# A change to a kernel

A Trainium2 kernel in Tile for eight cores. Each change is traced through the code before it is run; then its result is given, and at the end why.

## The inputs

From the reference program:

~~~python
kernel_name = 'mk_seq_postln_d1_jaxref_r8_218c4b'
~~~

The reference program's inputs, by name, type and shape, before any split over the cores:

~~~text
L0_attn_x: bfloat16 [16, 256, 128]
L0_attn_ln0_w: bfloat16 [128]
L0_attn_ln0_b: bfloat16 [128]
L0_attn_ln1_w: bfloat16 [128]
L0_attn_ln1_b: bfloat16 [128]
L0_attn_ln2_w: bfloat16 [128]
L0_attn_ln2_b: bfloat16 [128]
L0_attn_time_decay: bfloat16 [128]
L0_attn_time_first: bfloat16 [128]
L0_attn_tmk: bfloat16 [128]
L0_attn_tmv: bfloat16 [128]
L0_attn_tmr: bfloat16 [128]
L0_attn_Wk: bfloat16 [128, 128]
L0_attn_Wv: bfloat16 [128, 128]
L0_attn_Wr: bfloat16 [128, 128]
L0_attn_Wo: bfloat16 [128, 128]
L0_attn_cmk: bfloat16 [128]
L0_attn_cmr: bfloat16 [128]
L0_attn_Wfk: bfloat16 [512, 128]
L0_attn_Wfr: bfloat16 [128, 128]
L0_attn_Wfv: bfloat16 [128, 512]
L0_ffn_Ws1: bfloat16 [128, 512]
L0_ffn_bs1: bfloat16 [512]
L0_ffn_Ws2: bfloat16 [256, 128]
L0_ffn_bs2: bfloat16 [128]
L0_ffn_We1: bfloat16 [12, 128, 768]
L0_ffn_be1: bfloat16 [12, 768]
L0_ffn_We2: bfloat16 [12, 384, 128]
L0_ffn_be2: bfloat16 [12, 128]
L0_ffn_Wr: bfloat16 [128, 12]
L0_ffn_br: bfloat16 [12]
~~~

## The kernel

This version passes the check below. Lines that stand in the diff are not repeated here, as marked.

~~~python
# ... lines 1 to 3 stand in the diff
from concourse.libnrt import get_dma_mask_from_physical, logical_to_physical_core_id
F32 = mybir.dt.float32
F32R = mybir.dt.float32r
# ... lines 7 to 18 stand in the diff
    nc = tc.nc
# ... lines 20 to 363 stand in the diff
~~~

## The check

Each version is built for the chip and then run in the instruction-level simulator with its race detector on. The run must end, and the outputs must be finite and agree with the reference within bounds. A version can fail by a data race, a semaphore race, a deadlock, NaN or inf, wrong values, a read of memory that it has not written, or a refusal by the build. The simulator fills memory that was never written with NaN and refuses most reads of bytes that still belong to an earlier tile. Tile gives a tile its slot at its first write; tiles of one tag take their slots in the order in which the code first writes them, while other ready work may be reordered; a deadlock over slots is found when the kernel is built.

## Change 1, to the kernel above

~~~diff
--- before.py
+++ after.py
@@ -1,3 +1,4 @@
+import contextlib
 import concourse.bass as bass
 from concourse import mybir
 from concourse.masks import make_identity
@@ -7,12 +8,11 @@
 BF16 = mybir.dt.bfloat16
 ALU = mybir.AluOpType
 AF = mybir.ActivationFunctionType
-AX = mybir.AxisListType
 ENG = mybir.EngineType
 E = 12
-HR = 384
 EPS = 1e-5
 T = 256
+GRP = 2
 def input_shard_spec():
     return {"L0_attn_x": (("core_a", "core_b", "hbm"), None, None)}
 def kernel(tc, ins, outs):
@@ -20,344 +20,393 @@
     A = lambda n: ins["L0_attn_" + n]
     M = lambda n: ins["L0_ffn_" + n]
     out = outs[0]
-    import contextlib
+    def nosync(later, earlier, why):
+        tc.add_manual_dep(later.ins, earlier.ins.name, mybir.DependencyInfo(mybir.DependencyClass.NoSync, mybir.DependencyReason.DATA), reason=why)
     with contextlib.ExitStack() as st:
         const = st.enter_context(tc.sbuf_pool(name="const", bufs=1))
-        wk = st.enter_context(tc.sbuf_pool(name="wk", bufs=2))
-        gp = st.enter_context(tc.sbuf_pool(name="gp", bufs=3))
+        gp = st.enter_context(tc.sbuf_pool(name="gp", bufs=4))
         dram = st.enter_context(tc.tile_pool(name="dram", bufs=1, space=bass.MemoryType.DRAM))
         ps = st.enter_context(tc.psum_pool(name="ps", bufs=1))
-        recv = const.tile([128, 7, 2, T], BF16, name="recv")
-        nc.gpsimd.memset(recv[:], 0.0)
+        sb = lambda name, shape, dt=F32: const.tile(shape, dt, name=name)
+        recv = [sb(f"recv{s}", [128, 7, T], BF16) for s in range(2)]
+        eps = sb("eps", [128, 1])
+        nc.vector.memset(eps[:], EPS)
+        mhalf = sb("mhalf", [128, 2])
+        nc.vector.memset(mhalf[:], -0.5)
+        c36 = sb("c36", [128, 1])
+        nc.vector.memset(c36[:], 36.0)
+        one = sb("one", [128, 1])
+        nc.vector.memset(one[:], 1.0)
+        warm = sb("warm", [128, 1])
+        nc.scalar.activation(out=warm[:], in_=eps[:], func=AF.Exp)
+        nc.scalar.activation(out=warm[:], in_=eps[:], func=AF.Ln)
         xt = []
         for s in range(2):
-            x = const.tile([128, 2, 128], BF16, name=f"x{s}")
-            nc.sync.dma_start(out=x[:], in_=A("x")[s].rearrange("(j p) c -> p j c", p=128))
+            x = sb(f"x{s}", [128, 2, 128], BF16)
+            nc.sync.dma_start(out=x[:], in_=A("x")[s].rearrange("(p j) c -> p j c", j=2))
             xt.append(x)
-        def bcast_row(name, ap, n, eng):
-            t = const.tile([128, n], BF16, name=name)
-            eng.dma_start(out=t[:], in_=ap[None, :].to_broadcast([128, n]))
-            return t
-        w0b = bcast_row("w0b", A("ln0_w"), 128, nc.scalar)
-        b0b = bcast_row("b0b", A("ln0_b"), 128, nc.scalar)
         def load(name, ap, shape, eng):
-            t = const.tile(shape, BF16, name=name)
+            t = sb(name, shape, BF16)
             eng.dma_start(out=t[:], in_=ap)
             return t
-        cols_names = ["ln1_w", "ln1_b", "tmk", "tmv", "tmr", "time_decay", "time_first", "ln2_w", "ln2_b", "cmk", "cmr"]
-        cols = const.tile([128, len(cols_names)], BF16, name="cols")
+        w0b = load("w0b", A("ln0_w")[None, :].to_broadcast([128, 128]), [128, 128], nc.scalar)
+        b0b = load("b0b", A("ln0_b")[None, :].to_broadcast([128, 128]), [128, 128], nc.scalar)
         Wk = load("Wk", A("Wk")[:, :], [128, 128], nc.sync)
         Wv = load("Wv", A("Wv")[:, :], [128, 128], nc.scalar)
-        Wr = load("Wr", A("Wr")[:, :], [128, 128], nc.sync)
-        for i, n in enumerate(cols_names[:7]):
+        Wr = load("Wr", A("Wr")[:, :], [128, 128], nc.scalar)
+        early = ["tmk", "ln1_w", "ln1_b", "time_decay", "time_first", "tmv", "tmr"]
+        late = ["ln2_w", "ln2_b", "cmk", "cmr"]
+        cols = sb("cols", [128, 11], BF16)
+        for i, n in enumerate(early):
             nc.sync.dma_start(out=cols[:, i : i + 1], in_=A(n)[:, None])
-        w127 = const.tile([E, 768], BF16, name="w127")
-        nc.gpsimd.dma_start(out=w127[:], in_=M("We1")[:, 127, :])
-        ws127 = const.tile([1, 512], BF16, name="ws127")
-        nc.gpsimd.dma_start(out=ws127[:], in_=M("Ws1")[127:128, :])
-        Wo = load("Wo", A("Wo")[:, :], [128, 128], nc.sync)
-        for i, n in enumerate(cols_names[7:]):
-            nc.sync.dma_start(out=cols[:, 7 + i : 8 + i], in_=A(n)[:, None])
-        Wfk = load("Wfk", A("Wfk").rearrange("(b p) c -> p b c", p=128), [128, 4, 128], nc.sync)
-        Wfr = load("Wfr", A("Wfr")[:, :], [128, 128], nc.sync)
-        Wfv = load("Wfv", A("Wfv")[:, :], [128, 512], nc.sync)
-        identf = const.tile([128, 128], F32, name="identf")
+        identf = sb("identf", [128, 128])
         make_identity(nc, identf[:])
-        ident = const.tile([128, 128], BF16, name="ident")
+        ident = sb("ident", [128, 128], BF16)
         nc.vector.tensor_copy(out=ident[:], in_=identf[:])
-        neg = const.tile([E, 768], BF16, name="neg")
-        nc.vector.tensor_scalar_mul(out=neg[:], in0=w127[:], scalar1=-1.0)
-        negs = const.tile([1, 512], BF16, name="negs")
-        nc.vector.tensor_scalar_mul(out=negs[:], in0=ws127[:], scalar1=-1.0)
-        dneg = dram.tile([E, 768], BF16, name="dneg")
-        dnegs = dram.tile([1, 512], BF16, name="dnegs")
-        nc.sync.dma_start(out=dneg[:], in_=neg[:])
-        nc.sync.dma_start(out=dnegs[:], in_=negs[:])
-        Wra = const.tile([128, E], BF16, name="Wra")
-        nc.sync.dma_start(out=Wra[:], in_=M("Wr")[:, :])
-        wrb = const.tile([128, E], BF16, name="wrb")
-        nc.sync.dma_start(out=wrb[:], in_=M("Wr")[127:128, :].to_broadcast([128, E]))
-        nc.vector.tensor_tensor(out=Wra[:], in0=Wra[:], in1=wrb[:], op=ALU.subtract)
-        nc.sync.dma_start(out=Wra[127:128, :], in_=M("br")[None, :])
-        Ws1 = const.tile([128, 512], BF16, name="Ws1")
-        nc.sync.dma_start(out=Ws1[:], in_=dnegs[:].to_broadcast([128, 512]))
-        nc.gpsimd.dma_start(out=Ws1[0:127, :], in_=M("Ws1")[0:127, :], accum_op=ALU.add)
-        nc.sync.dma_start(out=Ws1[127:128, :], in_=M("bs1")[None, :])
-        We1, We2 = [], []
-        Ws2 = load("Ws2", M("Ws2").rearrange("(b p) d -> p b d", p=128), [128, 2, 128], nc.sync)
-        b2 = const.tile([E + 1, 128], BF16, name="b2")
-        nc.sync.dma_start(out=b2[0:E, :], in_=M("be2")[:, :])
-        nc.sync.dma_start(out=b2[E : E + 1, :], in_=M("bs2")[None, :])
-        for e in range(E):
-            t = const.tile([128, 768], BF16, name=f"We1_{e}")
-            nc.sync.dma_start(out=t[:], in_=dneg[e : e + 1, :].to_broadcast([128, 768]))
-            nc.gpsimd.dma_start(out=t[0:127, :], in_=M("We1")[e, 0:127, :], accum_op=ALU.add)
-            nc.sync.dma_start(out=t[127:128, :], in_=M("be1")[e : e + 1, :])
-            We1.append(t)
-            We2.append(load(f"We2_{e}", M("We2")[e].rearrange("(b p) d -> p b d", p=128), [128, 3, 128], nc.sync))
-        colf = const.tile([128, 11], F32, name="colf")
-        C = {n: colf[:, i : i + 1] for i, n in enumerate(cols_names)}
-        nc.vector.tensor_copy(out=colf[:, 0:7], in_=cols[:, 0:7])
-        nc.vector.tensor_copy(out=colf[:, 7:11], in_=cols[:, 7:11])
-        om = const.tile([128, 11], F32, name="om")
-        nc.vector.tensor_scalar(out=om[:, 0:7], in0=cols[:, 0:7], scalar1=-1.0, scalar2=1.0, op0=ALU.mult, op1=ALU.add)
-        nc.vector.tensor_scalar(out=om[:, 7:11], in0=cols[:, 7:11], scalar1=-1.0, scalar2=1.0, op0=ALU.mult, op1=ALU.add)
-        OM = {n: om[:, i : i + 1] for i, n in enumerate(cols_names)}
-        wdec = const.tile([128, 1], F32, name="wdec")
+        for r in recv:
+            nc.gpsimd.memset(r[:], 0.0)
+        w127 = load("w127", M("We1")[:, 127, :], [E, 768], nc.gpsimd)
+        ws127 = load("ws127", M("Ws1")[127:128, :], [1, 512], nc.gpsimd)
+        colf = sb("colf", [128, 11])
+        om = sb("om", [128, 11])
+        C = {n: colf[:, i : i + 1] for i, n in enumerate(early + late)}
+        OM = {n: om[:, i : i + 1] for i, n in enumerate(early + late)}
+        def prep_cols(a, b):
+            nc.vector.tensor_copy(out=colf[:, a:b], in_=cols[:, a:b])
+            nc.vector.tensor_scalar(out=om[:, a:b], in0=cols[:, a:b], scalar1=-1.0, scalar2=1.0, op0=ALU.mult, op1=ALU.add)
+        prep_cols(0, 7)
+        wdec = sb("wdec", [128, 1])
         nc.scalar.activation(out=wdec[:], in_=C["time_decay"], func=AF.Exp)
         nc.vector.tensor_scalar_mul(out=wdec[:], in0=wdec[:], scalar1=-1.0)
-        mhalf = const.tile([128, 2], F32, name="mhalf")
-        nc.vector.memset(mhalf[:], -0.5)
-        pt1 = ps.tile([128, 3, 128], BF16, name="pt1", tag="mm", bufs=3)
-        for i, w in enumerate((Wk, Wv, Wr)):
-            nc.tensor.transpose(pt1[:, i, :], w[:], ident[:])
         AB = {}
-        for i, n in enumerate(("tmk", "tmv", "tmr")):
-            a = const.tile([128, 128], F32R, name=f"A_{n}")
-            b = const.tile([128, 128], F32R, name=f"B_{n}")
-            nc.scalar.activation(out=a[:], in_=pt1[:, i, :], func=AF.Copy, scale=C[n])
-            nc.scalar.activation(out=b[:], in_=pt1[:, i, :], func=AF.Copy, scale=OM[n])
+        for n, w in (("tmk", Wk), ("tmv", Wv), ("tmr", Wr)):
+            pt = ps.tile([128, 128], BF16, name="pw_" + n, tag="m", bufs=2)
+            nc.tensor.transpose(pt[:], w[:], ident[:])
+            a = sb(f"A_{n}", [128, 128], F32R)
+            b = sb(f"B_{n}", [128, 128], F32R)
+            nc.scalar.activation(out=a[:], in_=pt[:], func=AF.Copy, scale=C[n])
+            nc.scalar.activation(out=b[:], in_=pt[:], func=AF.Copy, scale=OM[n])
             AB[n] = (a, b)
-        pt2 = ps.tile([128, 6, 128], BF16, name="pt2", tag="mm", bufs=3)
-        for i in range(4):
-            nc.tensor.transpose(pt2[:, i, :], Wfv[:, i * 128 : (i + 1) * 128], ident[:])
-        nc.tensor.transpose(pt2[:, 4, :], Wo[:], ident[:])
-        nc.tensor.transpose(pt2[:, 5, :], Wfr[:], ident[:])
-        WT = const.tile([128, 5, 128], F32R, name="WT")
-        nc.scalar.activation(out=WT[:], in_=pt2[:, 0:5, :], func=AF.Copy, scale=0.5)
-        frA = const.tile([128, 128], F32R, name="frA")
-        frB = const.tile([128, 128], F32R, name="frB")
-        nc.scalar.activation(out=frA[:], in_=pt2[:, 5, :], func=AF.Copy, scale=C["cmr"])
-        nc.scalar.activation(out=frB[:], in_=pt2[:, 5, :], func=AF.Copy, scale=OM["cmr"])
-        pt3 = ps.tile([128, 4, 128], BF16, name="pt3", tag="mm", bufs=3)
-        for i in range(4):
-            nc.tensor.transpose(pt3[:, i, :], Wfk[:, i, :], ident[:])
-        fkA = const.tile([128, 4, 128], F32R, name="fkA")
-        fkB = const.tile([128, 4, 128], F32R, name="fkB")
-        nc.scalar.activation(out=fkA[:], in_=pt3[:], func=AF.Copy, scale=C["cmk"])
-        nc.scalar.activation(out=fkB[:], in_=pt3[:], func=AF.Copy, scale=OM["cmk"])
-        def ln_stats(src, tag):
-            s6 = wk.tile([128, 2, 6], F32, name="s6", tag="s6" + tag)
-            mv = wk.tile([128, 2, 2], F32, name="mv", tag="mv" + tag)
-            for j in range(2):
-                nc.vector.bn_stats(out=s6[:, j, :], in_=src[:, j, :])
-            for j in range(2):
-                nc.vector.bn_aggr(out=mv[:, j, :], in_=s6[:, j, :])
-            ve = wk.tile([128, 2], F32, name="ve", tag="ve" + tag)
-            nc.vector.tensor_scalar_add(out=ve[:], in0=mv[:, :, 1], scalar1=EPS)
-            r = wk.tile([128, 2], F32, name="r", tag="r" + tag)
-            nc.gpsimd.tensor_tensor(out=r[:], in0=ve[:], in1=mhalf[:], op=ALU.pow)
-            return mv, r
-        def normalize(dst, src, mv, r, eng, n=128):
-            for j in range(2):
-                eng.tensor_scalar(out=dst[:, j, 0:n], in0=src[:, j, 0:n], scalar1=mv[:, j, 0:1], scalar2=r[:, j : j + 1], op0=ALU.subtract, op1=ALU.mult)
-        def to_channels(hn, wname, bname):
-            pt = ps.tile([128, T], F32, name="pt", tag="mm", bufs=3)
-            for j in range(2):
-                nc.tensor.transpose(pt[:, j * 128 : (j + 1) * 128], hn[:, j, :], identf[:])
-            h = wk.tile([128, T + 2], F32R, name="h")
-            nc.vector.memset(h[:, 0:2].bitcast(F32), 0.0)
-            nc.scalar.activation(out=h[:, 2 : T + 2], in_=pt[:], func=AF.Identity, scale=C[wname], bias=C[bname])
-            return h
-        st_y = [None, None]
+        FF = {}
+        def prep_ffn():
+            Wo = load("Wo", A("Wo")[:, :], [128, 128], nc.sync)
+            for i, n in enumerate(late):
+                nc.sync.dma_start(out=cols[:, 7 + i : 8 + i], in_=A(n)[:, None])
+            Wfk = load("Wfk", A("Wfk").rearrange("(b p) c -> p b c", p=128), [128, 4, 128], nc.sync)
+            Wfr = load("Wfr", A("Wfr")[:, :], [128, 128], nc.sync)
+            Wfv = load("Wfv", A("Wfv")[:, :], [128, 512], nc.sync)
+            prep_cols(7, 11)
+            pt2 = ps.tile([128, 6, 128], BF16, name="pt2", tag="m", bufs=2)
+            nc.tensor.transpose(pt2[:, 4, :], Wo[:], ident[:])
+            for i in range(4):
+                nc.tensor.transpose(pt2[:, i, :], Wfv[:, i * 128 : (i + 1) * 128], ident[:])
+            nc.tensor.transpose(pt2[:, 5, :], Wfr[:], ident[:])
+            FF["WT"] = WT = sb("WT", [128, 5, 128], F32R)
+            nc.scalar.copy(out=WT[:], in_=pt2[:, 0:5, :])
+            FF["frA"] = frA = sb("frA", [128, 128], F32R)
+            FF["frB"] = frB = sb("frB", [128, 128], F32R)
+            nc.scalar.activation(out=frA[:], in_=pt2[:, 5, :], func=AF.Copy, scale=C["cmr"])
+            nc.scalar.activation(out=frB[:], in_=pt2[:, 5, :], func=AF.Copy, scale=OM["cmr"])
+            pt3 = ps.tile([128, 4, 128], BF16, name="pt3", tag="m", bufs=2)
+            for i in range(4):
+                nc.tensor.transpose(pt3[:, i, :], Wfk[:, i, :], ident[:])
+            FF["fkA"] = fkA = sb("fkA", [128, 4, 128], F32R)
+            FF["fkB"] = fkB = sb("fkB", [128, 4, 128], F32R)
+            nc.scalar.activation(out=fkA[:], in_=pt3[:], func=AF.Copy, scale=C["cmk"])
+            nc.scalar.activation(out=fkB[:], in_=pt3[:], func=AF.Copy, scale=OM["cmk"])
+        MW = {}
+        def prep_moe():
+            neg = sb("neg", [E, 768], BF16)
+            nc.gpsimd.tensor_scalar_mul(out=neg[:], in0=w127[:], scalar1=-1.0)
+            negs = sb("negs", [1, 512], BF16)
+            nc.gpsimd.tensor_scalar_mul(out=negs[:], in0=ws127[:], scalar1=-1.0)
+            dneg = dram.tile([E, 768], BF16, name="dneg")
+            dnegs = dram.tile([1, 512], BF16, name="dnegs")
+            nc.sync.dma_start(out=dneg[:], in_=neg[:])
+            nc.sync.dma_start(out=dnegs[:], in_=negs[:])
+            Ws1 = sb("Ws1", [128, 512], BF16)
+            nc.sync.dma_start(out=Ws1[0:127, :], in_=dnegs[:].to_broadcast([127, 512]))
+            nc.gpsimd.dma_start(out=Ws1[0:127, :], in_=M("Ws1")[0:127, :], accum_op=ALU.add)
+            nc.sync.dma_start(out=Ws1[127:128, :], in_=M("bs1")[None, :])
+            Wra = sb("Wra", [128, E], BF16)
+            nc.sync.dma_start(out=Wra[:], in_=M("Wr")[:, :])
+            wrb = load("wrb", M("Wr")[127:128, :].to_broadcast([128, E]), [128, E], nc.sync)
+            nc.gpsimd.tensor_tensor(out=Wra[:], in0=Wra[:], in1=wrb[:], op=ALU.subtract)
+            nc.sync.dma_start(out=Wra[127:128, :], in_=M("br")[None, :])
+            Ws2 = load("Ws2", M("Ws2").rearrange("(b p) d -> p b d", p=128), [128, 2, 128], nc.sync)
+            b2 = sb("b2", [E + 1, 128], BF16)
+            nc.sync.dma_start(out=b2[0:E, :], in_=M("be2")[:, :])
+            nc.sync.dma_start(out=b2[E : E + 1, :], in_=M("bs2")[None, :])
+            We1, We2 = [], []
+            for g in range(E // GRP):
+                e0, e1 = g * GRP, (g + 1) * GRP
+                t = sb(f"We1_{g}", [128, GRP, 768], BF16)
+                nc.sync.dma_start(out=t[0:127], in_=dneg[e0:e1, :][None].to_broadcast([127, GRP, 768]))
+                nc.gpsimd.dma_start(out=t[0:127], in_=M("We1")[e0:e1, 0:127, :].rearrange("e d h -> d e h"), accum_op=ALU.add)
+                nc.sync.dma_start(out=t[127:128], in_=M("be1")[e0:e1, :][None])
+                w = load(f"We2_{g}", M("We2")[e0:e1].rearrange("e (b p) d -> p (e b) d", p=128), [128, GRP * 3, 128], nc.sync)
+                for i in range(GRP):
+                    We1.append(t[:, i, :])
+                    We2.append(w[:, 3 * i : 3 * i + 3, :])
+            MW.update(Ws1=Ws1, Wra=Wra, Ws2=Ws2, b2=b2, We1=We1, We2=We2)
+        state = [None, None]
         def attn(s):
+            P = lambda name, shape, dt=F32: ps.tile(shape, dt, name=name, tag=("ga"[P0.pop(0)] if s == 0 else "m"), bufs=2)
+            P0 = [i % 2 for i in range(40)]
+            W = lambda name, shape, dt=F32: sb(f"{name}_{s}", shape, dt)
+            def ln_stats(src, id, act):
+                s6 = W("s6" + id, [128, 2, 6])
+                mv = W("mv" + id, [128, 2, 2])
+                for j in range(2):
+                    nc.vector.bn_stats(out=s6[:, j, :], in_=src[:, j, :])
+                for j in range(2):
+                    nc.vector.bn_aggr(out=mv[:, j, :], in_=s6[:, j, :])
+                r = W("r" + id, [128, 2])
+                if act:
+                    lv = W("lv" + id, [128, 2])
+                    nc.scalar.activation(out=lv[:], in_=mv[:, :, 1], func=AF.Ln, bias=eps[:])
+                    nc.scalar.activation(out=r[:], in_=lv[:], func=AF.Exp, scale=-0.5)
+                else:
+                    ve = W("ve" + id, [128, 2])
+                    nc.vector.tensor_scalar_add(out=ve[:], in0=mv[:, :, 1], scalar1=EPS)
+                    nc.gpsimd.tensor_tensor(out=r[:], in0=ve[:], in1=mhalf[:], op=ALU.pow)
+                return mv, r
+            def normalize(dst, src, mv, r, eng, n=128):
+                for j in range(2):
+                    eng.tensor_scalar(out=dst[:, j, 0:n], in0=src[:, j, 0:n], scalar1=mv[:, j, 0:1], scalar2=r[:, j : j + 1], op0=ALU.subtract, op1=ALU.mult)
+            def to_channels(hn, id, wname, bname):
+                pt = P("pt" + id, [128, 2, 128])
+                for j in range(2):
+                    nc.tensor.transpose(pt[:, j, :], hn[:, j, :], identf[:])
+                h = W("h" + id, [128, T + 2], F32R)
+                nc.vector.memset(h[:, 0:2].bitcast(F32), 0.0)
+                nc.scalar.activation(out=h[:, 2 : T + 2].rearrange("c (p j) -> c j p", j=2), in_=pt[:], func=AF.Identity, scale=C[wname], bias=C[bname])
+                return h
             x = xt[s]
-            mv0, r0 = ln_stats(x, "a")
-            x0 = wk.tile([128, 2, 128], F32, name="x0")
+            mv0, r0 = ln_stats(x, "0", True)
+            x0 = W("x0", [128, 2, 128])
             for j in range(2):
                 nc.vector.scalar_tensor_tensor(out=x0[:, j, :], in0=x[:, j, :], scalar=mv0[:, j, 0:1], in1=w0b[:], op0=ALU.subtract, op1=ALU.mult)
                 nc.vector.scalar_tensor_tensor(out=x0[:, j, :], in0=x0[:, j, :], scalar=r0[:, j : j + 1], in1=b0b[:], op0=ALU.mult, op1=ALU.add)
-            mv1, r1 = ln_stats(x0, "a")
-            hn = wk.tile([128, 2, 128], F32, name="hn")
+            mv1, r1 = ln_stats(x0, "1", True)
+            hn = W("hn", [128, 2, 128])
             normalize(hn, x0, mv1, r1, nc.vector)
-            h = to_channels(hn, "ln1_w", "ln1_b")
-            pk = ps.tile([128, T], F32, name="pk", tag="mm", bufs=3)
-            pvr = ps.tile([128, 2, T], F32, name="pvr", tag="mm", bufs=3)
+            h = to_channels(hn, "1", "ln1_w", "ln1_b")
+            pk = P("pk", [128, T])
+            pvr = P("pvr", [128, 2, T])
             for dst, n in ((pk[:], "tmk"), (pvr[:, 0, :], "tmv"), (pvr[:, 1, :], "tmr")):
                 a, b = AB[n]
                 nc.tensor.matmul(dst, lhsT=a[:], rhs=h[:, 2 : T + 2], start=True, stop=False)
                 nc.tensor.matmul(dst, lhsT=b[:], rhs=h[:, 1 : T + 1], start=False, stop=True)
-            pp = wk.tile([128, T + 1], F32, name="pp")
+            pp = W("pp", [128, T + 1])
             nc.vector.memset(pp[:, 0:1], -1e38)
             nc.vector.tensor_tensor_scan(out=pp[:, 1 : T + 1], data0=wdec[:, 0:1].to_broadcast([128, T]), data1=pk[:], initial=-1e38, op0=ALU.add, op1=ALU.max)
-            d = wk.tile([128, T], F32, name="d")
+            v = W("v", [128, T])
+            nc.scalar.copy(out=v[:], in_=pvr[:, 0, :])
+            er = W("er", [128, T])
+            nc.scalar.activation(out=er[:], in_=pvr[:, 1, :], func=AF.Relu, bias=c36[:])
+            nc.scalar.activation(out=er[:], in_=er[:], func=AF.Exp, scale=-1.0, bias=c36[:])
+            nc.gpsimd.tensor_scalar_add(out=er[:], in0=er[:], scalar1=1.0)
+            d = W("d", [128, T])
             nc.vector.tensor_tensor(out=d[:], in0=pk[:], in1=pp[:, 0:T], op=ALU.subtract)
-            q = wk.tile([128, 4, T], F32, name="q")
             wd, tf = wdec[:, 0:1], C["time_first"]
+            q = W("q", [128, 4, T])
             nc.vector.tensor_scalar(out=q[:, 0, :], in0=d[:], scalar1=wd, scalar2=0.0, op0=ALU.subtract, op1=ALU.min)
-            nc.vector.tensor_scalar(out=q[:, 2, :], in0=d[:], scalar1=wd, scalar2=0.0, op0=ALU.subtract, op1=ALU.max)
-            nc.vector.tensor_scalar(out=q[:, 1, :], in0=d[:], scalar1=tf, scalar2=0.0, op0=ALU.add, op1=ALU.min)
-            nc.vector.tensor_scalar(out=q[:, 3, :], in0=d[:], scalar1=tf, scalar2=0.0, op0=ALU.add, op1=ALU.max)
-            ex = wk.tile([128, 6, T], F32, name="ex")
-            nc.scalar.activation(out=ex[:, 1:4:2, :], in_=q[:, 0:2, :], func=AF.Exp)
-            xl = nc.scalar.activation(out=ex[:, 4:6, :], in_=q[:, 2:4, :], func=AF.Exp, scale=-1.0)
-            th = wk.tile([128, T], F32, name="th")
-            nc.scalar.activation(out=th[:], in_=pvr[:, 1, :], func=AF.Tanh, scale=0.5)
-            nc.vector.tensor_tensor(out=ex[:, 0:3:2, :], in0=ex[:, 1:4:2, :], in1=pvr[:, 0:1, :].to_broadcast([128, 2, T]), op=ALU.mult)
-            ab = wk.tile([128, 2, T + 1], F32, name="ab")
+            nc.gpsimd.tensor_scalar(out=q[:, 3, :], in0=d[:], scalar1=tf, scalar2=0.0, op0=ALU.add, op1=ALU.max)
+            nc.vector.tensor_scalar(out=q[:, 1, :], in0=d[:], scalar1=wd, scalar2=0.0, op0=ALU.subtract, op1=ALU.max)
+            nc.vector.tensor_scalar(out=q[:, 2, :], in0=d[:], scalar1=tf, scalar2=0.0, op0=ALU.add, op1=ALU.min)
+            ex = W("ex", [128, 4, T])
+            for i, sc in ((0, 1.0), (1, -1.0), (2, 1.0), (3, -1.0)):
+                nc.scalar.activation(out=ex[:, i, :], in_=q[:, i, :], func=AF.Exp, scale=sc)
+            ab = W("ab", [128, 2, T + 1])
             nc.vector.memset(ab[:, :, 0:1], 0.0)
-            for i in range(2):
-                nc.vector.tensor_tensor_scan(out=ab[:, i, 1 : T + 1], data0=ex[:, 4, :], data1=ex[:, i, :], initial=0.0, op0=ALU.mult, op1=ALU.add)
-            nd = wk.tile([128, 2, T], F32, name="nd")
-            nc.vector.tensor_tensor(out=nd[:], in0=ab[:, :, 0:T], in1=ex[:, 5:6, :].to_broadcast([128, 2, T]), op=ALU.mult)
-            nc.vector.tensor_tensor(out=nd[:], in0=nd[:], in1=ex[:, 2:4, :], op=ALU.add)
-            rec = wk.tile([128, T], F32, name="rec")
-            nc.vector.reciprocal(out=rec[:], in_=nd[:, 1, :])
-            nc.vector.scalar_tensor_tensor(out=nd[:, 0, :], in0=th[:], scalar=1.0, in1=nd[:, 0, :], op0=ALU.add, op1=ALU.mult)
-            sat = wk.tile([128, T], F32R, name="sat")
-            nc.vector.tensor_tensor(out=sat[:], in0=nd[:, 0, :], in1=rec[:], op=ALU.mult)
-            po = ps.tile([128, 2, 128], F32, name="po", tag="mm", bufs=3)
-            for j in range(2):
-                nc.tensor.matmul(po[:, j, :], lhsT=sat[:, j * 128 : (j + 1) * 128], rhs=WT[:, 4, :], start=True, stop=True)
-            x1 = wk.tile([128, 2, 128], F32, name="x1")
-            nc.vector.tensor_tensor(out=x1[:], in0=po[:], in1=x0[:], op=ALU.add)
-            xx = wk.tile([128, 2, 128], F32, name="xx")
-            nc.gpsimd.tensor_tensor(out=xx[:], in0=x1[:], in1=x[:], op=ALU.add)
-            mv2, r2 = ln_stats(x1, "a")
-            hn2 = wk.tile([128, 2, 128], F32, name="hn2")
+            ev = W("ev", [128, T])
+            nc.vector.tensor_tensor(out=ev[:], in0=ex[:, 0, :], in1=v[:], op=ALU.mult)
+            nc.vector.tensor_tensor_scan(out=ab[:, 1, 1 : T + 1], data0=ex[:, 1, :], data1=ex[:, 0, :], initial=0.0, op0=ALU.mult, op1=ALU.add)
+            e2v = W("e2v", [128, T])
+            nc.gpsimd.tensor_tensor(out=e2v[:], in0=ex[:, 2, :], in1=v[:], op=ALU.mult)
+            den = W("den", [128, T])
+            nc.vector.tensor_tensor(out=den[:], in0=ab[:, 1, 0:T], in1=ex[:, 3, :], op=ALU.mult)
+            nc.vector.tensor_tensor(out=den[:], in0=den[:], in1=ex[:, 2, :], op=ALU.add)
+            nc.vector.tensor_tensor(out=den[:], in0=den[:], in1=er[:], op=ALU.mult)
+            ld = W("ld", [128, T])
+            nc.scalar.activation(out=ld[:], in_=den[:], func=AF.Ln)
+            rec = W("rec", [128, T])
+            xl = nc.scalar.activation(out=rec[:], in_=ld[:], func=AF.Exp, scale=-1.0)
+            nc.vector.tensor_tensor_scan(out=ab[:, 0, 1 : T + 1], data0=ex[:, 1, :], data1=ev[:], initial=0.0, op0=ALU.mult, op1=ALU.add)
+            num = W("num", [128, T])
+            nc.vector.tensor_tensor(out=num[:], in0=ab[:, 0, 0:T], in1=ex[:, 3, :], op=ALU.mult)
+            nc.vector.tensor_tensor(out=num[:], in0=num[:], in1=e2v[:], op=ALU.add)
+            sat = W("sat", [128, 2, 128], F32R)
+            nc.vector.tensor_tensor(out=sat[:].rearrange("c j p -> c p j"), in0=num[:].rearrange("c (p j) -> c p j", j=2), in1=rec[:].rearrange("c (p j) -> c p j", j=2), op=ALU.mult)
+            if s == 0:
+                prep_ffn()
+            WT = FF["WT"]
+            x1 = P("x1", [128, 2, 128])
+            for j in range(2):
+                nc.tensor.matmul(x1[:, j, :], lhsT=identf[:], rhs=x0[:, j, :], start=j == 0, stop=False, skip_group_check=True)
+            for j in range(2):
+                nc.tensor.matmul(x1[:, j, :], lhsT=sat[:, j, :], rhs=WT[:, 4, :], start=False, stop=j == 1, skip_group_check=True)
+            mv2, r2 = ln_stats(x1, "2", s == 0)
+            hn2 = W("hn2", [128, 2, 128])
             normalize(hn2, x1, mv2, r2, nc.vector)
-            h2 = to_channels(hn2, "ln2_w", "ln2_b")
-            kf = wk.tile([128, 4, T], F32R, name="kf")
-            rl = wk.tile([128, 4, T], F32, name="rl")
+            xx = W("xx", [128, 2, 128])
+            nc.vector.tensor_tensor(out=xx[:], in0=x1[:], in1=x[:], op=ALU.add)
+            h2 = to_channels(hn2, "2", "ln2_w", "ln2_b")
+            jp = lambda ap: ap.rearrange("c (p j) -> c j p", j=2)
+            kf = W("kf", [128, 4, T], F32R)
+            rl = W("rl", [128, 4, T])
             for hb in range(2):
-                pf = ps.tile([128, 2, T], F32, name="pf", tag="mm", bufs=3)
+                pf = P(f"pf{hb}", [128, 2, T])
                 for i in range(2):
                     b = hb * 2 + i
-                    nc.tensor.matmul(pf[:, i, :], lhsT=fkA[:, b, :], rhs=h2[:, 2 : T + 2], start=True, stop=False)
-                    nc.tensor.matmul(pf[:, i, :], lhsT=fkB[:, b, :], rhs=h2[:, 1 : T + 1], start=False, stop=True)
+                    nc.tensor.matmul(pf[:, i, :], lhsT=FF["fkA"][:, b, :], rhs=jp(h2[:, 2 : T + 2]), start=True, stop=False)
+                    nc.tensor.matmul(pf[:, i, :], lhsT=FF["fkB"][:, b, :], rhs=jp(h2[:, 1 : T + 1]), start=False, stop=True)
                 nc.scalar.activation(out=rl[:, hb * 2 : hb * 2 + 2, :], in_=pf[:], func=AF.Relu)
                 nc.vector.tensor_tensor(out=kf[:, hb * 2 : hb * 2 + 2, :], in0=pf[:], in1=rl[:, hb * 2 : hb * 2 + 2, :], op=ALU.mult)
-            prr = ps.tile([128, 2, 128], F32, name="prr", tag="mm", bufs=3)
-            for j in range(2):
-                nc.tensor.matmul(prr[:, j, :], lhsT=h2[:, 2 + j * 128 : 2 + (j + 1) * 128], rhs=frA[:], start=True, stop=False)
-                nc.tensor.matmul(prr[:, j, :], lhsT=h2[:, 1 + j * 128 : 1 + (j + 1) * 128], rhs=frB[:], start=False, stop=True)
-            th2 = wk.tile([128, 2, 128], F32, name="th2")
-            nc.scalar.activation(out=th2[:], in_=prr[:], func=AF.Tanh, scale=0.5)
-            pkv = ps.tile([128, 2, 128], F32, name="pkv", tag="mm", bufs=3)
+            prr = P("prr", [128, 2, 128])
+            for j in range(2):
+                nc.tensor.matmul(prr[:, j, :], lhsT=h2[:, 2 + j : T + 2 : 2], rhs=FF["frA"][:], start=True, stop=False)
+                nc.tensor.matmul(prr[:, j, :], lhsT=h2[:, 1 + j : T + 1 : 2], rhs=FF["frB"][:], start=False, stop=True)
+            sg = W("sg", [128, 2, 128])
+            if s == 0:
+                nc.scalar.activation(out=sg[:], in_=prr[:], func=AF.Relu, bias=c36[:])
+                nc.scalar.activation(out=sg[:], in_=sg[:], func=AF.Exp, scale=-1.0, bias=c36[:])
+                nc.scalar.activation(out=sg[:], in_=sg[:], func=AF.Ln, bias=one[:])
+                nc.scalar.activation(out=sg[:], in_=sg[:], func=AF.Exp, scale=-1.0)
+            else:
+                nc.scalar.activation(out=sg[:], in_=prr[:], func=AF.Tanh, scale=0.5)
+                nc.gpsimd.tensor_scalar(out=sg[:], in0=sg[:], scalar1=0.5, scalar2=0.5, op0=ALU.mult, op1=ALU.add)
+            pkv = P("pkv", [128, 2, 128])
             for j in range(2):
                 for b in range(4):
                     nc.tensor.matmul(pkv[:, j, :], lhsT=kf[:, b, j * 128 : (j + 1) * 128], rhs=WT[:, b, :], start=b == 0, stop=b == 3)
-            sm = wk.tile([128, 2, 128], F32, name="sm")
-            nc.vector.scalar_tensor_tensor(out=sm[:], in0=th2[:], scalar=1.0, in1=pkv[:], op0=ALU.add, op1=ALU.mult)
+            sm = W("sm", [128, 2, 128])
+            nc.vector.tensor_tensor(out=sm[:], in0=pkv[:], in1=sg[:], op=ALU.mult)
             nc.vector.tensor_tensor(out=sm[:], in0=sm[:], in1=xx[:], op=ALU.add)
-            mv3, r3 = ln_stats(sm, "a")
-            ya = wk.tile([128, 2, 128], BF16, name="ya")
+            mv3, r3 = ln_stats(sm, "3", s == 0)
+            ya = W("ya", [128, 2, 128], BF16)
             nc.gpsimd.memset(ya[:, :, 127:128], 1.0)
             normalize(ya, sm, mv3, r3, nc.vector, 127)
-            yr = wk.tile([128, 2, 128], F32, name="yr")
+            if s == 0:
+                prep_moe()
+            pyt = P("pyt", [128, T], BF16)
+            for j in range(2):
+                nc.tensor.transpose(pyt[:, j * 128 : (j + 1) * 128], ya[:, j, :], ident[:])
+            yT = W("yT", [128, T], BF16)
+            nc.scalar.copy(out=yT[:], in_=pyt[:])
+            pl = P("pl", [128, 2, E])
+            for j in range(2):
+                nc.tensor.matmul(pl[:, j, :], lhsT=yT[:, j * 128 : (j + 1) * 128], rhs=MW["Wra"][:], start=True, stop=True)
+            m8 = W("m8", [128, 2, 8])
+            for j in range(2):
+                nc.vector.max(out=m8[:, j, :], in_=pl[:, j, :])
+            s12 = W("s12", [128, 2, 1])
+            nc.vector.tensor_tensor(out=s12[:], in0=m8[:, :, 0:1], in1=m8[:, :, 1:2], op=ALU.add)
+            z = W("z", [128, 2, E])
+            nc.vector.scalar_tensor_tensor(out=z[:], in0=pl[:], scalar=2.0, in1=s12[:].to_broadcast([128, 2, E]), op0=ALU.mult, op1=ALU.subtract)
+            tz = W("tz", [128, 2, E])
+            t1 = nc.scalar.activation(out=tz[:], in_=z[:], func=AF.Tanh, scale=1.0 / 3.0)
+            ge = W("ge", [128, 2, E])
+            for j in range(2):
+                nc.vector.tensor_scalar(out=ge[:, j, :], in0=pl[:, j, :], scalar1=m8[:, j, 1:2], scalar2=0.5, op0=ALU.is_ge, op1=ALU.mult)
+            w13 = W("w13", [128, 2, E + 1], BF16)
+            nc.gpsimd.memset(w13[:, :, E : E + 1], 1.0)
+            nc.vector.scalar_tensor_tensor(out=w13[:, :, 0:E], in0=tz[:], scalar=1.0, in1=ge[:], op0=ALU.add, op1=ALU.mult)
+            pwt = P("pwt", [E + 1, T], BF16)
+            for j in range(2):
+                nc.tensor.transpose(pwt[:, j * 128 : (j + 1) * 128], w13[:, j, :], ident[:])
+            wT = W("wT", [E + 1, T], BF16)
+            nc.vector.tensor_copy(out=wT[:], in_=pwt[:])
+            dw = dram.tile([E, T], BF16, name=f"dw{s}")
+            nc.sync.dma_start(out=dw[:], in_=wT[0:E, :])
+            wbc = W("wbc", [128, E, T], BF16)
+            nc.sync.dma_start(out=wbc[:], in_=dw[:][None].to_broadcast([128, E, T]))
+            yr = W("yr", [128, 2, 128])
             normalize(yr, sm, mv3, r3, nc.gpsimd)
-            pyt = ps.tile([128, T], BF16, name="pyt", tag="mm", bufs=3)
-            for j in range(2):
-                nc.tensor.transpose(pyt[:, j * 128 : (j + 1) * 128], ya[:, j, :], ident[:])
-            yT = wk.tile([128, T], BF16, name="yT")
-            nc.scalar.copy(out=yT[:], in_=pyt[:])
-            pl = ps.tile([128, 2, E], F32, name="pl", tag="mm", bufs=3)
-            for j in range(2):
-                nc.tensor.matmul(pl[:, j, :], lhsT=yT[:, j * 128 : (j + 1) * 128], rhs=Wra[:], start=True, stop=True)
-            lg = wk.tile([128, 2, E], F32, name="lg")
-            nc.vector.tensor_copy(out=lg[:], in_=pl[:])
-            m8 = wk.tile([128, 2, 8], F32, name="m8")
-            for j in range(2):
-                nc.vector.max(out=m8[:, j, :], in_=lg[:, j, :])
-            dm = wk.tile([128, 2], F32, name="dm")
-            nc.vector.tensor_tensor(out=dm[:], in0=m8[:, :, 0], in1=m8[:, :, 1], op=ALU.subtract)
-            tw = wk.tile([128, 2], F32, name="tw")
-            nc.scalar.activation(out=tw[:], in_=dm[:], func=AF.Tanh, scale=0.5 / 1.5)
-            w12 = wk.tile([128, 2, 2], F32, name="w12")
-            nc.vector.tensor_scalar(out=w12[:, 0, :], in0=tw[:], scalar1=0.5, scalar2=0.5, op0=ALU.mult, op1=ALU.add)
-            nc.vector.tensor_scalar(out=w12[:, 1, :], in0=tw[:], scalar1=-0.5, scalar2=0.5, op0=ALU.mult, op1=ALU.add)
-            wa = wk.tile([128, 2, E], F32, name="wa")
-            wb = wk.tile([128, 2, E], F32, name="wb")
-            for j in range(2):
-                nc.vector.tensor_scalar(out=wa[:, j, :], in0=lg[:, j, :], scalar1=m8[:, j, 0:1], scalar2=w12[:, 0, j : j + 1], op0=ALU.is_equal, op1=ALU.mult)
-                nc.vector.tensor_scalar(out=wb[:, j, :], in0=lg[:, j, :], scalar1=m8[:, j, 1:2], scalar2=w12[:, 1, j : j + 1], op0=ALU.is_equal, op1=ALU.mult)
-            w13 = wk.tile([128, 2, E + 1], BF16, name="w13")
-            nc.gpsimd.memset(w13[:, :, E : E + 1], 1.0)
-            nc.vector.tensor_tensor(out=w13[:, :, 0:E], in0=wa[:], in1=wb[:], op=ALU.add)
-            pwt = ps.tile([E + 1, T], BF16, name="pwt", tag="mm", bufs=3)
-            for j in range(2):
-                nc.tensor.transpose(pwt[:, j * 128 : (j + 1) * 128], w13[:, j, :], ident[:])
-            wT = wk.tile([E + 1, T], BF16, name="wT")
-            nc.vector.tensor_copy(out=wT[:], in_=pwt[:])
-            st_y[s] = dict(yT=yT, yr=yr, w13=w13, wT=wT, xl=xl)
-        def moe(s, after):
-            y = st_y[s]
-            yT, w13 = y["yT"], y["w13"]
-            acc = ps.tile([128, 2, 128], F32, name="acc", tag="acc", bufs=1)
-            for j in range(2):
-                nc.tensor.matmul(acc[:, j, :], lhsT=y["wT"][:, j * 128 : (j + 1) * 128], rhs=b2[:], start=j == 0, stop=False, skip_group_check=True)
-            blocks = [(-1, b) for b in range(2)]
-            for e in range(E):
-                blocks += [(e, b) for b in range(3)]
+            state[s] = dict(yT=yT, yr=yr, w13=w13, wT=wT, wbc=wbc, xl=xl, t1=t1)
+        def moe(s):
+            y = state[s]
+            yT = y["yT"]
+            acc = ps.tile([128, 2, 128], F32, name=f"acc{s}", tag="acc", bufs=2)
+            for j in range(2):
+                nc.tensor.matmul(acc[:, j, :], lhsT=y["wT"][:, j * 128 : (j + 1) * 128], rhs=MW["b2"][:], start=j == 0, stop=False, skip_group_check=True)
+            blocks = [(-1, b) for b in range(2)] + [(e, b) for e in range(E) for b in range(3)]
             xs = {}
             def need_xs(p):
-                if p in xs:
-                    return
-                pw = ps.tile([128, 2, 2, 128], F32, name="pw", tag="mm", bufs=3)
-                for i in range(2):
-                    for j in range(2):
-                        nc.tensor.matmul(pw[:, i, j, :], lhsT=w13[:, j, 2 * p + i : 2 * p + i + 1].to_broadcast([128, 128]), rhs=ident[:], start=True, stop=True)
-                t = gp.tile([128, 2, T], BF16, name="xs")
-                nc.vector.tensor_tensor(out=t[:], in0=pw[:].rearrange("p a b c -> p a (b c)"), in1=yT[:, None, :].to_broadcast([128, 2, T]), op=ALU.mult)
-                xs[p] = t
+                if p not in xs:
+                    t = sb(f"xs{s}_{p}", [128, 2, T], BF16)
+                    eng = nc.vector if p == 0 else nc.gpsimd
+                    eng.tensor_tensor(out=t[:], in0=y["wbc"][:, 2 * p : 2 * p + 2, :], in1=yT[:, None, :].to_broadcast([128, 2, T]), op=ALU.mult)
+                    xs[p] = t
+                return xs[p]
             n_units = len(blocks) // 2
             for u in range(n_units):
                 blk = blocks[2 * u : 2 * u + 2]
                 pg = ps.tile([128, 2, T], F32, name="pg", tag="g", bufs=2)
                 pa = ps.tile([128, 2, T], F32, name="pa", tag="a", bufs=2)
                 for i, (e, b) in enumerate(blk):
-                    W, half = (Ws1, 256) if e < 0 else (We1[e], 384)
+                    W, half = (MW["Ws1"], 256) if e < 0 else (MW["We1"][e], 384)
                     nc.tensor.matmul(pg[:, i, :], lhsT=W[:, half + b * 128 : half + (b + 1) * 128], rhs=yT[:], start=True, stop=True)
                 for i, (e, b) in enumerate(blk):
-                    if e >= 0:
-                        need_xs(e // 2)
-                    W = Ws1 if e < 0 else We1[e]
-                    rhs = yT[:] if e < 0 else xs[e // 2][:, e % 2, :]
+                    W = MW["Ws1"] if e < 0 else MW["We1"][e]
+                    rhs = yT[:] if e < 0 else need_xs(e // 2)[:, e % 2, :]
                     nc.tensor.matmul(pa[:, i, :], lhsT=W[:, b * 128 : (b + 1) * 128], rhs=rhs, start=True, stop=True)
-                gl = gp.tile([128, 2, T], BF16, name="gl")
+                gl = gp.tile([128, 2, T], BF16, name="gl", bufs=8)
                 g = nc.scalar.activation(out=gl[:], in_=pg[:], func=AF.Gelu)
-                if u == 0 and after is not None:
-                    tc.add_manual_dep(g.ins, after.ins.name, mybir.DependencyInfo(mybir.DependencyClass.NoSync, mybir.DependencyReason.DATA), reason="act tables")
+                if u == 0 and s == 0:
+                    nosync(g, state[1]["xl"], "activation tables")
                 act = gp.tile([128, 2, T], BF16, name="act")
                 nc.vector.tensor_tensor(out=act[:], in0=pa[:], in1=gl[:], op=ALU.mult)
+                if u == 4:
+                    for j in range(2):
+                        nc.tensor.matmul(acc[:, j, :], lhsT=identf[:], rhs=y["yr"][:, j, :], start=False, stop=False, skip_group_check=True)
                 last = u == n_units - 1
                 for i, (e, b) in enumerate(blk):
-                    W2 = Ws2[:, b, :] if e < 0 else We2[e][:, b, :]
+                    W2 = MW["Ws2"][:, b, :] if e < 0 else MW["We2"][e][:, b, :]
                     for j in range(2):
                         nc.tensor.matmul(acc[:, j, :], lhsT=act[:, i, j * 128 : (j + 1) * 128], rhs=W2, start=False, stop=last and i == 1, skip_group_check=True)
-            s2 = wk.tile([128, 2, 128], F32, name="s2")
-            nc.vector.tensor_tensor(out=s2[:], in0=acc[:], in1=y["yr"][:], op=ALU.add)
-            mv, r = ln_stats(s2, "f")
-            o = const.tile([128, 2, 128], BF16, name=f"o{s}")
-            normalize(o, s2, mv, r, nc.vector)
+            s6 = sb(f"fs6_{s}", [128, 2, 6])
+            mv = sb(f"fmv_{s}", [128, 2, 2])
+            for j in range(2):
+                nc.vector.bn_stats(out=s6[:, j, :], in_=acc[:, j, :])
+            for j in range(2):
+                nc.vector.bn_aggr(out=mv[:, j, :], in_=s6[:, j, :])
+            ve = sb(f"fve_{s}", [128, 2])
+            nc.vector.tensor_scalar_add(out=ve[:], in0=mv[:, :, 1], scalar1=EPS)
+            r = sb(f"fr_{s}", [128, 2])
+            nc.gpsimd.tensor_tensor(out=r[:], in0=ve[:], in1=mhalf[:], op=ALU.pow)
+            o = sb(f"o{s}", [128, 2, 128], BF16)
+            for j in range(2):
+                nc.vector.tensor_scalar(out=o[:, j, :], in0=acc[:, j, :], scalar1=mv[:, j, 0:1], scalar2=r[:, j : j + 1], op0=ALU.subtract, op1=ALU.mult)
             return o
         def root_mask(arm, rank):
             base = arm.logical - arm.logical % 8
             src = logical_to_physical_core_id(base + rank, arm.node_id_4)
             dst = logical_to_physical_core_id(base, arm.node_id_4)
             return get_dma_mask_from_physical(src, dst)
-        ov = out.rearrange("(r s) (j p) c -> r s p j c", s=2, p=128)
+        ov = out.rearrange("(r s) (p j) c -> s p r (j c)", s=2, j=2)
         attn(0)
         attn(1)
-        with tc.collective(replica_groups=[list(range(8))], shared_outs=[recv[:]], sems=2) as cc:
+        nosync(state[0]["t1"], state[1]["xl"], "activation tables")
+        with tc.collective(replica_groups=[list(range(8))], shared_outs=[r[:] for r in recv], sems=2) as cc:
             for s in range(2):
-                o = moe(s, st_y[1]["xl"] if s == 0 else None)
-                nc.sync.dma_start(out=ov[0, s], in_=o[:])
+                o = moe(s)
+                flat = o[:].rearrange("p j c -> p (j c)")
+                nc.sync.dma_start(out=ov[s, :, 0, :], in_=flat)
                 for arm in tc.SwitchCoreId([ENG.Pool], n=128):
                     rank = arm.logical % 8
                     root_phys = logical_to_physical_core_id(arm.logical - rank, arm.node_id_4)
                     if rank == 0:
-                        cc.wait_entry_barrier(synchronizes=[recv[:, :, s, :]])
-                        cc.wait_inc(cc.sems[s], sum(root_mask(arm, r).bit_count() for r in range(1, 8)), acquire=[recv[:, :, s, :]])
+                        cc.wait_entry_barrier(synchronizes=[recv[s][:]])
+                        cc.wait_inc(cc.sems[s], sum(root_mask(arm, r).bit_count() for r in range(1, 8)), acquire=[recv[s][:]])
                     else:
-                        mask = root_mask(arm, rank)
                         cc.remote_dma(
-                            recv[:, rank - 1, s, :],
-                            o[:].rearrange("p j c -> p (j c)"),
+                            recv[s][:, rank - 1, :],
+                            flat,
                             remote_sem=cc.sems[s],
                             pid=root_phys % 8,
                             routing_id=arm.pa.rid,
-                            dma_engine_mask=mask,
+                            dma_engine_mask=root_mask(arm, rank),
                         )
-                for rk in range(1, 8):
-                    nc.sync.dma_start(out=ov[rk, s], in_=recv[:, rk - 1, s, :].rearrange("p (j c) -> p j c", j=2))
+                nc.sync.dma_start(out=ov[s, :, 1:8, :], in_=recv[s][:])
~~~

### Trace

1. The hunks, in order.
- Imports and constants: `contextlib` moves up; `AX` and `HR` go; `GRP = 2` arrives.
- Setup: `nosync`; pool `wk` goes, `gp` gets 4 buffers; `recv` splits in two; `eps`, `c36`, `one`, `warm` arrive and `mhalf` moves up; x is loaded as token 2p+j.
- Weights: `prep_cols`, `prep_ffn`, `prep_moe`; the experts are loaded in pairs.
- Attention: PSUM tags g/a for s=0 and m for s=1; sigmoid and rsqrt through Exp and Ln; x1 accumulated in PSUM; router rewritten; `dw` and `wbc` added.
- MoE: `xs` from `wbc`, `yr` added by matmul, two `acc` slots.
- Output: `ov` reordered, one store from each `recv[s]`.

2. PSUM space. Tags m, g, a and acc have two slots each, so 8 banks. The largest tiles are `pvr`, `pf`, `pg` and `pa` at 2·256·4 = 2048 bytes, one bank; `pt2` is 6·128·2 = 1536. All 8 banks are used and none exceeded.

3. SBUF is no longer recycled through `wk`. Per stream: wbc 6 KiB, xs 6, q/ex/kf/rl 16, about 20 tiles of 1 KiB, ab 2, small ones: near 51 KiB, so about 102 for both. We1 is 18, We2 9, recv 7, other weights about 20, gp 12. The total is near 170 KiB, well under the roughly 208 KiB the Trainium skill's page on SBUF gives as usable.

4. Could bufs=1 in `const` make two live tiles share a slot? The names carry the stream and an id: `x0_0` against `x0`, `r0_0`, `h1_0`, `xs0_3`. The passing code's `load` kept many weights alive through one variable `t` with only `name=` differing, so the name selects the slot. No name repeats in this pool, and `dw{s}` differs from `dneg`.

5. Token order. `x[p,j]` is token 2p+j. `h[:, 2 : T + 2].rearrange("c (p j) -> c j p", j=2)` puts pt[c,j,p] at column 2+2p+j, which restores time. The scan then runs over t = 0..255. `sat` receives num at t=2p+j in [c,j,p], so `x1[:, j, :]` lands on rows p. For `h2`, j=0 reads 2:258:2 and 1:257:2, j=1 reads 3:258:2 and 2:257:2, each 128 elements, the previous token one lower. `jp` gives the same (j p) order to `pf`, whose `kf` slice j·128.. meets pkv[:, j]. The output view `(p j) c -> s p r (j c)` inverts it, and slot rank−1 goes to r=rank.

6. Attention arithmetic. Before, exps came from min/max of d−wd and d+tf at ex 1,3,4,5. Now q0/q1 are min/max of d−wd, q2/q3 of d+tf, and signs (1,−1,1,−1) make ex0, ex1, ex2, ex3 the same four. The denominator scan uses ex1 and ex0, then ex3 and ex2. The numerator uses ev and e2v. `er` = 1+exp(−max(r,−36)), so 1/(den·er) contains the sigmoid, and the dropped 0.5 in WT matches the full sigmoid here and in `sg`. The largest exponential is e^36, about 4e15, finite in fp32; Ln receives a positive den because one of the exponents in ex2, ex3 is zero and b is positive after t=0 (ex0=1 at t=0, and later one of ex0, ex1 is 1); at t=0 d+tf is large, q2=0 and ex2=1.

7. PSUM accumulation in x1. The matmul for j=0 has start, which per the Trainium skill's page on PSUM clears the bits of the whole bank; j=1 without start finds clear bits and overwrites; the `sat` matmuls then add. `acc` does the same with b2, and the `yr` identity matmul at u=4 adds between units. No second start occurs in that bank while the group is open.

8. Engine legality. Does GpSimd touch PSUM? Its inputs, d, ex, v, er, ve, sg, sm, wbc, yT and w127 among them, are all SBUF; `xx` moved to VectorE because x1 is in PSUM. VectorE two-input operations have at most one tensor in PSUM: wdec with pk in the scan, pk with pp, x1 with x, pf with rl, pkv with sg, pl with s12, pa with gl. The PSUM outputs of transposes match their input dtype. F32R operands with step 2 stay 4-byte aligned; the Trainium skill does not say that this dtype needs unit step. The matmul output [128,256] against a [128,2,128] moving view agrees in element count.

9. Router. z = 2l−(m1+m2) is ±(m1−m2) for the two winners; (tanh(z/3)+1)·0.5 equals the earlier weights. `ge` zeroes the others. w13 column E is memset to 1 for bs2. `dw` takes wT[0:E] and `wbc` reads it afterwards through a tracked DRAM tile, so row e, time (j p) matches yT's columns.

10. Weights. `t[0:127]` is filled with −row 127, accumulated, and row 127 gets be1 separately, so all 128 are written. The We2 view merges (e b) since the e stride 384·128 equals 3·128·128. `Ws1` follows the same order.

11. Is the edge `nosync(state[0]["t1"], state[1]["xl"], ...)` a cycle? t1 stands earlier in the code than xl. The ancestors of xl in stream 1 are x1 input tile, AB, h, pk, pvr, q, ex, den. Its PSUM tag m holds pw×3, pt2, pt3, then pt1, pk, pvr; the releases of those come from weight activations and stream 1's own reads. None waits for t1. While t1 waits, stream 0 holds `pl` at most in g, and the delayed `pwt` is in a; stream 1 uses neither. Other ready ScalarE work may overtake, so no cycle forms. How the builder records an edge towards a later-created instruction is not shown.

12. Slots in m for stream 1: pt1, pk, then pvr after h reads pt1; x1 waits for d or for er/v, whichever frees a slot first, pt2 for the other, and pf0 for h2's read of pt2 or for hn2 and xx. Each release precedes its taker. For MoE, g and a are freed by Gelu and by `act`; xs tiles are singles.

13. Collective. `recv[s]` memsets precede `shared_outs`; the root waits for the entry barrier and the count on `cc.sems[s]` with `acquire=[recv[s][:]]`, and the final store follows. Pool on the root blocks in s=0 for peers that have no dependence on the root's later work, so xs for s=1 merely waits.

14. Weighing. The riskiest access is t1's forward edge; its order closes because stream 1 takes only tag m before xl. Next come the step-2 F32R operands. No definite fault follows from the lines; the forecast is that it passes, with some doubt over builder checks.

Verdict before the run: it passes the check (chance of passing: 77 in 100).

### Result

The version passed the check.

## Why change 1 passed

A near version produced NaN or inf:

~~~text
concourse.bass_interp.WorkerFailure: Worker process crashed during simulation: 1 (exit code 1), 2 (exit code 1), 3 (exit code 1), 4 (exit code 1), 5 (exit code 1), 6 (exit code 1), 7 (exit code 1), 8 (exit code 1)
Worker 1 raised bass_rust.NonfiniteError: dt.float32@pvr_207_set+256:[[512, 128], [1, 256]]_acted has 1 nonfinite elements, 0.0030517578125%
(The other workers' errors are in this exception's `raised`, and on stderr.)
~~~

From that version to this one:

~~~diff
--- before.py
+++ after.py
@@ -34,4 +34,8 @@
         mhalf = sb("mhalf", [128, 2])
         nc.vector.memset(mhalf[:], -0.5)
+        c36 = sb("c36", [128, 1])
+        nc.vector.memset(c36[:], 36.0)
+        one = sb("one", [128, 1])
+        nc.vector.memset(one[:], 1.0)
         warm = sb("warm", [128, 1])
         nc.scalar.activation(out=warm[:], in_=eps[:], func=AF.Exp)
@@ -60,4 +64,6 @@
         ident = sb("ident", [128, 128], BF16)
         nc.vector.tensor_copy(out=ident[:], in_=identf[:])
+        for r in recv:
+            nc.gpsimd.memset(r[:], 0.0)
         w127 = load("w127", M("We1")[:, 127, :], [E, 768], nc.gpsimd)
         ws127 = load("ws127", M("Ws1")[127:128, :], [1, 512], nc.gpsimd)
@@ -199,6 +205,7 @@
             nc.scalar.copy(out=v[:], in_=pvr[:, 0, :])
             er = W("er", [128, T])
-            nc.scalar.activation(out=er[:], in_=pvr[:, 1, :], func=AF.Exp, scale=-1.0)
-            nc.gpsimd.tensor_scalar(out=er[:], in0=er[:], scalar1=1e16, scalar2=1.0, op0=ALU.min, op1=ALU.add)
+            nc.scalar.activation(out=er[:], in_=pvr[:, 1, :], func=AF.Relu, bias=c36[:])
+            nc.scalar.activation(out=er[:], in_=er[:], func=AF.Exp, scale=-1.0, bias=c36[:])
+            nc.gpsimd.tensor_scalar_add(out=er[:], in0=er[:], scalar1=1.0)
             d = W("d", [128, T])
             nc.vector.tensor_tensor(out=d[:], in0=pk[:], in1=pp[:, 0:T], op=ALU.subtract)
@@ -264,7 +271,7 @@
             sg = W("sg", [128, 2, 128])
             if s == 0:
-                nc.scalar.activation(out=sg[:], in_=prr[:], func=AF.Exp, scale=-1.0)
-                nc.gpsimd.tensor_scalar(out=sg[:], in0=sg[:], scalar1=1e16, scalar2=1.0, op0=ALU.min, op1=ALU.add)
-                nc.scalar.activation(out=sg[:], in_=sg[:], func=AF.Ln)
+                nc.scalar.activation(out=sg[:], in_=prr[:], func=AF.Relu, bias=c36[:])
+                nc.scalar.activation(out=sg[:], in_=sg[:], func=AF.Exp, scale=-1.0, bias=c36[:])
+                nc.scalar.activation(out=sg[:], in_=sg[:], func=AF.Ln, bias=one[:])
                 nc.scalar.activation(out=sg[:], in_=sg[:], func=AF.Exp, scale=-1.0)
             else:
~~~

The place most likely to break was the sigmoid built from Exp. In the near version, `func=AF.Exp, scale=-1.0` read `pvr[:, 1, :]` directly, and the bound came afterwards, in `op0=ALU.min` with 1e16. The message names a tensor derived from `pvr` at +256, the second half, ending in `_acted`, with one nonfinite element. 0.0030517578125% is one in 32768, which is 128·256, so exactly one element overflowed on worker 1, the only worker whose error is printed. That fits Exp of a receptance below about −88, beyond fp32; the check stopped the run at the activation's own result, before the minimum could act (the message does not print the receptance itself; bounding this argument removed the fault).

This version bounds the argument first. `func=AF.Relu, bias=c36[:]` gives max(r+36, 0), and the next Exp with `scale=-1.0, bias=c36[:]` gives exp(36−max(r+36, 0)), at most e^36, about 4.3e15. Adding one and multiplying by `den` stays finite. `sg` for s=0 has the same pair of lines, with `bias=one[:]` supplying the one inside Ln.

The deciding rule comes from the message: an activation result must itself be finite; a later clamp is too late. The older kernel used Tanh with scale 0.5, which is bounded. The near diff also adds the `recv` memsets; its message does not concern them.

On a chip. No chip run of this version is shown, and a pass in the simulator leaves that open.

The trace in hindsight. The forecast was right. Step 6 decided it: "max(r,−36)" and "e^36, about 4e15, finite in fp32" are the bound that the near version lacked. Step 14 nevertheless ranked t1's forward edge as riskiest, not this overflow.

Step 13 is too wide where it says "Pool on the root blocks in s=0 for peers" and that xs for s=1 therefore waits, and loose where "the root waits for the entry barrier and the count": `cc.wait_inc` by default only declares the count, and the reads of `recv[s]` with `acquire=[recv[s][:]]` wait for it; the root's Pool waits at `cc.wait_entry_barrier`, but is not held by the count.

The result settles, for the build and simulator, the step-2 F32R views and the recording of the forward edge, which step 11 left open. Steps 4 and 12 lean on allocator behaviour, step 4 by analogy with the passing code's `load`.

To carry over. When a bounded activation such as Tanh is replaced by Exp, check that the Exp argument is limited before the instruction; a minimum on its result comes too late for this check.
